# A change to a kernel

A Trainium2 kernel in raw Bass. Each change is traced through the code before it is run; then its result is given, and at the end why.

## The inputs

From the reference program:

~~~python
kernel_name = 'mk_seq_postln_d1_jaxref_r4_386a6e'
_drawn_inputs = setup_inputs
def setup_inputs(seed: int=0):
    np.random.seed(seed)
    _w = jnp.asarray
    def _L0_attn_setup():
        import jax, jax.numpy as jnp
        import numpy as np
        B, N, D = (2, 1024, 512)
        H, DH, W = (8, 128, 128)
        SCALE = 8.0
        def _l2norm(t):
            return t / jnp.maximum(jnp.linalg.norm(t, axis=-1, keepdims=True), 1e-12)
        key = jax.random.key(seed)
        ks = jax.random.split(key, 5)
        return {'x': jax.random.normal(ks[0], (B, N, D), jnp.float32), 'Wq': jax.random.normal(ks[1], (H * DH, D), jnp.float32) * 0.02, 'Wkv': jax.random.normal(ks[2], (2 * H * DH, D), jnp.float32) * 0.02, 'q_scale': jnp.ones((DH,), jnp.float32), 'k_scale': jnp.ones((DH,), jnp.float32), 'Wg': jax.random.normal(ks[3], (H, D), jnp.float32) * 0.02, 'bg': jnp.zeros((H,), jnp.float32), 'Wo': jax.random.normal(ks[4], (D, H * DH), jnp.float32) * 0.02}
    _L0_attn_in = _L0_attn_setup()
    def _L0_ffn_setup():
        import jax, jax.numpy as jnp
        import numpy as np
        B, S, DIM = (2, 512, 512)
        INTER = 256
        E = 8
        K = 2
        N_SHARED = 1
        ROUTE_SCALE = 1.0
        key = jax.random.key(seed)
        ks = jax.random.split(key, 8)
        s_in = 1.0 / np.sqrt(DIM)
        s_hid = 1.0 / np.sqrt(INTER)
        return {'x': jax.random.normal(ks[0], (B, S, DIM), dtype=jnp.float32), 'gate_w': jax.random.normal(ks[1], (E, DIM), dtype=jnp.float32) * s_in, 'w1': jax.random.normal(ks[2], (E, INTER, DIM), dtype=jnp.float32) * s_in, 'w2': jax.random.normal(ks[3], (E, DIM, INTER), dtype=jnp.float32) * s_hid, 'w3': jax.random.normal(ks[4], (E, INTER, DIM), dtype=jnp.float32) * s_in, 'ws1': jax.random.normal(ks[5], (N_SHARED * INTER, DIM), dtype=jnp.float32) * s_in, 'ws2': jax.random.normal(ks[6], (DIM, N_SHARED * INTER), dtype=jnp.float32) * s_hid, 'ws3': jax.random.normal(ks[7], (N_SHARED * INTER, DIM), dtype=jnp.float32) * s_in}
    _L0_ffn_in = _L0_ffn_setup()
    _d = {'L0_attn_x': _L0_attn_in['x'], 'L0_attn_Wq': _L0_attn_in['Wq'], 'L0_attn_Wkv': _L0_attn_in['Wkv'], 'L0_attn_q_scale': _L0_attn_in['q_scale'], 'L0_attn_k_scale': _L0_attn_in['k_scale'], 'L0_attn_Wg': _L0_attn_in['Wg'], 'L0_attn_bg': _L0_attn_in['bg'], 'L0_attn_Wo': _L0_attn_in['Wo'], 'L0_ffn_gate_w': _L0_ffn_in['gate_w'], 'L0_ffn_w1': _L0_ffn_in['w1'], 'L0_ffn_w2': _L0_ffn_in['w2'], 'L0_ffn_w3': _L0_ffn_in['w3'], 'L0_ffn_ws1': _L0_ffn_in['ws1'], 'L0_ffn_ws2': _L0_ffn_in['ws2'], 'L0_ffn_ws3': _L0_ffn_in['ws3']}
    _x0 = _d['L0_attn_x']
    _d['L0_attn_x'] = jax.random.normal(jax.random.fold_in(jax.random.key(seed), 1), (4, 1024, 512), dtype=_x0.dtype)
    del _x0
    return _d
def setup_inputs(seed=0):
    import zlib
    import numpy as np
    out = dict(_drawn_inputs(seed))
    spreads = {'L0_attn_q_scale': (1.0, 0.6), 'L0_attn_k_scale': (1.0, 0.6), 'L0_attn_bg': (0.0, 0.8)}
    factors = {'L0_attn_Wq': 2.705, 'L0_attn_Wg': 5.837}
    for name, (base, spread) in spreads.items():
        noise = np.random.default_rng([zlib.crc32(name.encode()), seed]).standard_normal(out[name].shape)
        drawn = base * np.exp(spread * noise) if base else spread * noise
        out[name] = jnp.asarray(drawn.astype(out[name].dtype))
    for name, factor in factors.items():
        out[name] = (out[name] * factor).astype(out[name].dtype)
    return out
~~~

## The kernel

This version passes the check below. Parts that the changes do not touch are left out, as marked.

~~~python
from contextlib import ExitStack
import concourse.bass as bass
from concourse import mybir
ALU = mybir.AluOpType
ACT = mybir.ActivationFunctionType
F32 = mybir.dt.float32
F32R = mybir.dt.float32r
U32 = mybir.dt.uint32
I32 = mybir.dt.int32
AX_X = mybir.AxisListType.X
P = 128
D = 512
DC = D // P
H = 8
T = 4096
NT = T // P
# ... lines 17 to 19 left out
I = 256
# ... lines 21 to 23 left out
GRP = 512
HPG = GRP // P
NX = (2 * T + E * (P - 1)) // P
NX += NX % 2
S1 = 22
POOL_SPLITS = 2
NQ = NX + NT
NSC = 2 * NT
def block_kernel(nc, x, xT, wqkvT, woT, wgT, bg, qs, ks, gateT, w13T, w2T, out):
    x2_d = nc.dram_tensor("x2_d", [T, D], F32, kind="Internal").ap()
    slot_d = nc.dram_tensor("slot_d", [NX * P, 2], F32, kind="Internal").ap()
    eo_d = nc.dram_tensor("eo_d", [2 * T + NX * P, D], F32, kind="Internal").ap()
    z_d = nc.dram_tensor("z_d", [T, D], F32, kind="Internal").ap()
    with ExitStack() as ctx:
        def sem(name):
            return ctx.enter_context(nc.semaphore(name))
        def sbuf(stack, name, shape, dt=F32):
            return stack.enter_context(nc.sbuf_tensor(name, shape, dt))
        bank = [ctx.enter_context(nc.psum_tensor(f"bank{i}", [P, GRP], F32)) for i in range(8)]
        psA, psS, psT, psO, psY = bank[0:2], bank[2:4], bank[4:6], bank[6], bank[7]
# ... lines 44 to 47 left out
        bn6 = sbuf(ctx, "bn6", [P, 6])
# ... lines 49 to 57 left out
        sa = ExitStack()
        wh = sbuf(sa, "wh", [P, DC, 3 * H * P], F32R)
        wl = sbuf(sa, "wl", [P, DC, 3 * H * P], F32R)
        sw = ExitStack()
        passing = sbuf(sw, "passing", [P, 4, DC, GRP])
        sw.close()
        woh = sbuf(sa, "woh", [P, H, D], F32R)
        wol = sbuf(sa, "wol", [P, H, D], F32R)
# ... lines 66 to 76 left out
        xr = sbuf(sa, "xr", [P, 2, D])
# ... lines 78 to 102 left out
        sa.close()
        sb = ExitStack()
        s3 = ExitStack()
        ga = sbuf(s3, "ga", [P, 2, 2, D])
        gb = sbuf(s3, "gb", [P, 2, 2, D])
        zl = sbuf(s3, "zl", [P, 2, 2, D])
        oo = sbuf(s3, "oo", [P, 2, D])
        ve2 = sbuf(s3, "ve2", [P, 2])
        mv2 = sbuf(s3, "mv2", [P, 2, 2, 2])
        rs2 = sbuf(s3, "rs2", [P, 2, 2])
        nm2 = sbuf(s3, "nm2", [P, 2, 2])
        s3.close()
        s1 = ExitStack()
        wide_t = [sbuf(s1, f"r{n}", [P, NT, E]) for n in range(7)]
        r_m = sbuf(s1, "r_m", [P, NT])
        rev = sbuf(s1, "rev", [P, NT, E])
        tri = sbuf(s1, "tri", [P, P])
        ones = sbuf(s1, "ones", [P, P])
        carry = sbuf(s1, "carry", [P, E, NT])
        tot = sbuf(s1, "tot", [P, E, NT])
        inc = sbuf(s1, "inc", [P, E, NT])
        small = sbuf(s1, "small", [P, 6, E])
        small_i = sbuf(s1, "small_i", [P, 2, E], I32)
        jx = sbuf(s1, "jx", [P, NX, E])
        used = 4 * (11 * NT * E + NT + 2 * P + 8 * E + NX * E)
        sbuf(s1, "to_the_last_two_experts", [P, ((E - 2) * IC * GRP * 4 - used) // 4])
        fs = sbuf(s1, "fs", [P, DC, GRP])
        s1.close()
        w2e = sbuf(sb, "w2e", [P, E, IC, GRP])
        sh13h = sbuf(sb, "sh13h", [P, DC, GRP], F32R)
        sh13l = sbuf(sb, "sh13l", [P, DC, GRP], F32R)
        sh2 = sbuf(sb, "sh2", [P, IC, GRP])
        bx = sbuf(sb, "bx", [P, 2, D])
        bh = sbuf(sb, "bh", [P, 2, DC, P], F32R)
        bl = sbuf(sb, "bl", [P, 2, DC, P], F32R)
        gg = sbuf(sb, "gg", [P, 2, I])
        gT = sbuf(sb, "gT", [P, 2, IC, P])
        eo = sbuf(sb, "eo", [P, 2, D])
# ... lines 141 to 146 stand in the diff
        wg_in = sem("wg_in")
        small_in = sem("small_in")
        consts = sem("consts")
        kv_clear = sem("kv_clear")
        ident0 = sem("ident0")
        w_in = [sem(f"w_in{i}") for i in range(6)]
        w_hi = sem("w_hi")
        w_lo = sem("w_lo")
        wg_split = sem("wg_split")
        qks_s = sem("qks_s")
        xt_in = [sem(f"xt_in{i}") for i in range(2)]
        xr_in = [sem(f"xr_in{i}") for i in range(2)]
        x_hi = sem("x_hi")
        x_lo = sem("x_lo")
        proj = sem("proj")
        sq_s = sem("sq_s")
        ss_s = sem("ss_s")
        ssmax_s = sem("ssmax_s")
        rn_s = sem("rn_s")
        scaled = sem("scaled")
        z_half = sem("z_half")
        z_read = sem("z_read")
        ez_s = sem("ez_s")
        v_s = sem("v_s")
        tr_s = sem("tr_s")
        trev = sem("trev")
        sim_s = sem("sim_s")
        mask_s = sem("mask_s")
        masked = sem("masked")
        nmx_s = sem("nmx_s")
# ... lines 177 to 191 left out
        x2_s = sem("x2_s")
        x2t_s = sem("x2t_s")
        x2_hi = sem("x2_hi")
        x2_lo = sem("x2_lo")
        lg_s = sem("lg_s")
        lg_read = sem("lg_read")
        x2_out = [sem(f"x2_out{i}") for i in range(2)]
        rt = sem("rt")
        rt_exp = sem("rt_exp")
        tok0 = sem("tok0")
        tok_zero = sem("tok_zero")
        b_const = sem("b_const")
        counts = sem("counts")
        slots_s = sem("slots_s")
        scat = sem("scat")
        tok_in = sem("tok_in")
        tok_turned = sem("tok_turned")
        idx_s = sem("idx_s")
        fs_in = sem("fs_in")
        f_hi = sem("f_hi")
        f_lo = sem("f_lo")
        sh2_in = sem("sh2_in")
        w2_in = sem("w2_in")
        bx_in = [sem(f"bx_in{i}") for i in range(2)]
        bxg_in = [sem(f"bxg_in{i}") for i in range(2)]
        idxc_s = sem("idxc_s")
        dstc_s = sem("dstc_s")
        tx_s = sem("tx_s")
        bx_hi = sem("bx_hi")
# ... lines 221 to 226 stand in the diff
        tg_s = sem("tg_s")
        gt_s = sem("gt_s")
        eo_s = sem("eo_s")
        res_s2 = sem("res_s2")
        wres_s = sem("wres_s")
        eo_out = [sem(f"eo_out{i}") for i in range(2)]
        exo_out = [sem(f"exo_out{i}") for i in range(2)]
        g_in = [sem(f"g_in{i}") for i in range(2)]
        z_in = [sem(f"z_in{i}") for i in range(2)]
        y_s = sem("y_s")
        fbn = sem("fbn")
        fmv = sem("fmv")
        fve = sem("fve")
        frs = sem("frs")
        fnm = sem("fnm")
        o_s = sem("o_s")
        o_out = [sem(f"o_out{i}") for i in range(2)]
        turns = {e.engine: sem(f"turns{n}") for n, e in enumerate((nc.sync, nc.gpsimd, nc.vector, nc.tensor))}
        block = ctx.enter_context(nc.Block())
        PROJ = ["q0", "z", "k0", "q1", "k1", "v0", "v1"]
        QKV_COLS = {"q0": 0, "k0": H * P, "q1": GRP, "k1": H * P + GRP, "v0": 2 * H * P, "v1": 2 * H * P + GRP}
        PROJ_QK = ["q0", "k0", "q1", "k1"]
        W_LOADS = ["q0", "k0", "q1", "k1", "v0", "v1"]
        def projected(s, name):
            return 7 * s + PROJ.index(name) + 1
        NW = 8
        def in_steps(eng, step):
            for s in range(4):
                step(s, s % 2)
# ... lines 256 to 261 left out
        def settled(eng):
            eng.sem_inc(turns[eng.engine], 1)
        def stages(s, middle):
            return (middle or s < NT), (middle or 1 <= s <= NT), (middle or 2 <= s <= NT + 1), (middle or s >= 3)
        def kind(q):
            return None if q < 0 or q >= NQ else "ex" if S1 <= q < S1 + NX else "sh"
        def row(q, q0):
            return q - S1 if kind(q0) == "ex" else q if q0 < S1 else q - NX
        def shape_of(q):
            return ([kind(q + k) for k in range(-4, 4)], min(q, 8), q < 2 * E, q < 2 * E - 2,
                    max(-12, q - S1) if q < S1 else 0, max(0, min(q - S1 - NX, 5)))
        def taken(q, q0):
            return (res_s2 if kind(q0) == "sh" else wres_s), row(q, q0) + 1
        def stored(q, q0):
            n = row(q, q0) - q0 % 2 if kind(q0) == "sh" else row(q, q0) - q0 % 2
            return (eo_out if kind(q0) == "sh" else exo_out)[q0 % 2], 8 * n + 16
        def tile_steps(eng, step):
            q = 0
            while q < NQ:
                n = 1
                while q + 2 * n < NQ and all(shape_of(q + k) == shape_of(q + 2 * n + k) for k in range(2)):
                    n += 1
                if n > 1:
                    with eng.Fori(q // 2, q // 2 + n) as i:
                        step(2 * i, q, i)
                        step(2 * i + 1, q + 1, i)
                else:
                    step(q, q, q // 2)
                    step(q + 1, q + 1, q // 2)
                q += 2 * n
            step(NQ, NQ, NQ // 2)
        PAIRS = NT // 2
        FIRST = S1 + NX
# ... lines 295 to 300 stand in the diff
            eng.wait_ge(lg_read, NT)
            for q in x2_out:
                eng.wait_ge(q, 16 * NT // 2)
        @block.sync
        def _(sp):
            sp.dma_start(xt[:, 0, :, :], xT[:, 0:P].rearrange("(c p) n -> p c n", p=P)).then_inc(xt_in[0], 16)
            for n in range(NW):
                if n >= 6:
                    sp.wait_ge(w_lo, n - 5)
                if n < 6:
                    c0 = [0, H * P, GRP, H * P + GRP, 2 * H * P, 2 * H * P + GRP][n]
                    src = wqkvT[:, c0:c0 + GRP].rearrange("(c p) n -> p c n", p=P)
                else:
                    src = woT[(n - 6) * HPG * P:(n - 5) * HPG * P, :].rearrange("(c p) n -> p c n", p=P)
                sp.dma_start(stage[n % 6], src).then_inc(w_in[n % 6], 16)
            def weights(e, n, part):
                if part == 0 and not (isinstance(n, int) and n == 0):
                    sp.wait_ge(f_lo, n)
                    settled(sp)
                c = slice(part * DC // 2, (part + 1) * DC // 2)
                src = w13T[bass.ds(e, 1), :, :].rearrange("a (c p) n -> p (a c) n", p=P)
                sp.dma_start(fs[:, c, :], src[:, c, :]).then_inc(fs_in, 16)
            def load(q, q0):
                sp.dma_start(bx[:, q0 % 2, :], x2_d[bass.ds(row(q, q0) * P, P), :]).then_inc(bx_in[q0 % 2], 16)
            def load_residual(q, q0):
                if q0 >= 2:
                    sp.wait_ge(*stored(q - 2, q0 - 2))
                    settled(sp)
                sp.dma_start(eo[:, q0 % 2, :], x2_d[bass.ds(row(q, q0) * P, P), :]).then_inc(res_in[q0 % 2], 16)
            def step(s, par, middle=False):
# ... lines 331 to 342 left out
                if middle or s + 1 < NT:
                    if middle or s >= 1:
                        sp.wait_ge(x_lo, s)
                        settled(sp)
                    sp.dma_start(xt[:, 1 - par, :, :],
                                 xT[:, bass.ds((s + 1) * P, P)].rearrange("(c p) n -> p c n", p=P))\
                      .then_inc(xt_in[1 - par], 16)
                if out_on:
                    w = s - 2
                    sp.wait_ge(x2_s, w + 1)
                    settled(sp)
                    sp.dma_start(x2_d[bass.ds(w * P, P), :], xr[:, par, :]).then_inc(x2_out[par], 16)
                if proj_on:
                    if middle or s >= 2:
                        sp.wait_ge(x2_out[par], 16 * (s // 2) if not middle else 8 * (s - par))
                        settled(sp)
                        sp.wait_ge(x2t_s, s - 1)
                        settled(sp)
                    sp.dma_start(xr[:, par, :], x[bass.ds(s * P, P), :]).then_inc(xr_in[par], 16)
            in_steps(sp, step)
            phase_a_over(sp)
            for part in range(2):
                weights(0, 1, part)
            def combine(c, c0):
                b = c0 % 2
                if c0 < PAIRS:
                    if c0 >= 2:
                        sp.wait_ge(y_s, 2 * c - 2)
                        settled(sp)
                    for dst, src in ((ga, eo_d), (gb, eo_d[T:2 * T, :])):
                        sp.dma_start(dst[:, b, :, :],
                                     src[bass.ds(c * 2 * P, 2 * P), :].rearrange("(t p) n -> p t n", p=P))\
                          .then_inc(g_in[b], 16)
                if c0 >= 2:
                    for k in range(2):
# ... lines 378 to 384 stand in the diff
            def step(q, q0, half):
                par = q0 % 2
                if kind(q0 + 2) == "sh":
                    sp.wait_ge(tx_s, q + 1)
                    settled(sp)
# ... lines 390 to 397 stand in the diff
                    e = q0 - (S1 - 9)
                    if e == 0:
                        sp.wait_ge(slots_s, 1)
                    if e == E - 2:
                        sp.wait_ge(f_lo, E + 1)
                    sp.dma_start(w2e[:, e, :, :], w2T[e, :, :].rearrange("(c p) n -> p c n", p=P)).then_inc(w2_in, 16)
                if q0 == FIRST + 1:
                    for i in range(2):
                        sp.wait_ge(exo_out[i], 16 * NX // 2)
                    sp.wait_ge(eo_s, FIRST)
# ... lines 408 to 414 stand in the diff
                      .then_inc(eo_out[1 - par], 16)
                if q0 == S1 - 4:
                    sp.wait_ge(scat, 16 * NSC)
# ... lines 418 to 424 stand in the diff
                sp.wait_ge(q, 16 * NT // 2)
        @block.gpsimd
        def _(pool):
            def split_x(s, par, first=False):
                pool.wait_ge(xt_in[par], 8 * (s - par) + 16)
                if not first:
                    pool.wait_ge(proj, 7 * (s - 1))
                settled(pool)
                pool.tensor_copy(xh[:, par, :, :], xt[:, par, :, :]).then_inc(x_hi, 1)
                pool.wait_ge(x_hi, s + 1)
                pool.tensor_tensor(xl[:, par, :, :], xt[:, par, :, :], xh[:, par, :, :].bitcast(F32), ALU.subtract)\
                    .then_inc(x_lo, 1)
            split_x(0, 0, first=True)
            pool.memset(ident[:, :], 0.0).then_inc(ident0, 1)
            pool.memset(nhalf[:, :], -0.5).then_inc(consts, 1)
            pool.memset(mask[:, :, :, :], 0.0).then_inc(ident0, 1)
            pool.memset(prevm[:, :], 0.0).then_inc(ident0, 1)
            pool.memset(flag[:, :], 0.0).then_inc(ident0, 1)
            pool.iota(rec[:, :, :, 0], pattern=[[P, NT], [T, 2]], base=0, channel_multiplier=1,
                      allow_small_or_imprecise_dtypes=True).then_inc(consts, 1)
            empty = slot_f[:, :, :].rearrange("p a j -> p (a j)").rearrange("p (j a) -> p j a", a=2)
            pool.iota(empty[:, :, 0], pattern=[[1, NX]], base=2 * T, channel_multiplier=NX,
                      allow_small_or_imprecise_dtypes=True).then_inc(tok0, 1)
            pool.memset(empty[:, :, 1], 0.0).then_inc(tok0, 1)
            pool.wait_ge(tok0, 2)
            pool.dma_start(slot_d.rearrange("(p j) a -> p j a", p=P), empty).then_inc(tok_zero, 16)
            pool.wait_ge(ident0, 4)
            pool.affine_select(out=ident[:, :], in_=ident[:, :], compare_op=ALU.not_equal, fill=1.0, base=0,
                               pattern=[[-1, P]], channel_multiplier=1).then_inc(consts, 1)
            for slot in range(2):
# ... lines 455 to 482 left out
            def normalise(u, g):
                pool.wait_ge(gs_s, 2 * u + g + 1)
                pool.wait_ge(exp_s, 2 * u + g + 1)
                pool.tensor_tensor(pp[:, g * HPG:(g + 1) * HPG, :], pp[:, g * HPG:(g + 1) * HPG, :],
                                   gs[:, g * HPG:(g + 1) * HPG].unsqueeze(2).to_broadcast([P, HPG, 2 * P]),
# ... lines 488 to 511 left out
            in_steps(pool, step)
            phase_a_over(pool)
            def scatter_records():
                pool.wait_ge(tok_zero, 16)
                pool.wait_ge(slots_s, 1)
                for i in range(NT):
                    for k in range(2):
                        pool.indirect_dma_start(out=slot_d,
                                                out_offset=bass.IndirectOffsetOnAxis(slot_u[:, k, i:i + 1], 0),
                                                in_=rec[:, i, k, :], in_offset=None).then_inc(scat, 16)
            def gather(q, q0):
                par = q0 % 2
                pool.wait_ge(tx_s, q - 1)
                settled(pool)
                pool.tensor_copy(idxc[:, par, :], idx_u[:, bass.ds(row(q, q0), 1)]).then_inc(idxc_s, 1)
                pool.wait_ge(idxc_s, row(q, q0) + 1)
                settled(pool)
                pool.indirect_dma_start(out=bx[:, par, :], out_offset=None, in_=x2_d,
                                        in_offset=bass.IndirectOffsetOnAxis(idxc[:, par, :], 0)).then_inc(bxg_in[par], 16)
            def scatter_results(q, q0):
                par = q0 % 2
                if q0 >= S1 + 2:
                    pool.wait_ge(*stored(q - 2, q0 - 2))
                    settled(pool)
                pool.tensor_copy(dstc[:, par, :], dst_u[:, bass.ds(row(q, q0), 1)]).then_inc(dstc_s, 1)
                pool.wait_ge(*taken(q, q0))
                settled(pool)
                pool.wait_ge(dstc_s, row(q, q0) + 1)
                settled(pool)
                pool.indirect_dma_start(out=eo_d, out_offset=bass.IndirectOffsetOnAxis(dstc[:, par, :], 0),
                                        in_=eo[:, par, :], in_offset=None).then_inc(exo_out[par], 16)
            def combine(c, c0):
                if 1 <= c0 <= PAIRS:
                    pool.wait_ge(fve, c)
                    pool.tensor_tensor(rs2[:, 1 - c0 % 2, :], ve2[:, :], nhalf[:, 0:2], ALU.pow).then_inc(frs, 1)
            def step(q, q0, half):
                if q0 % 2 and q0 < 2 * POOL_SPLITS:
                    e = bass.ds(half, 1)
                    pool.wait_ge(f_hi, half + 2)
                    settled(pool)
                    pool.tensor_tensor(w13l[:, e, :, :].rearrange("p a c n -> p (a c) n"), fs[:, :, :],
                                       w13h[:, e, :, :].rearrange("p a c n -> p (a c) n").bitcast(F32),
                                       ALU.subtract).then_inc(f_lo, 1)
                if q0 == 2 * POOL_SPLITS:
                    scatter_records()
                if kind(q0 + 3) == "ex":
                    if q0 + 3 == S1:
                        pool.wait_ge(idx_s, 1)
                    gather(q + 3, q0 + 3)
                if q0 >= 1 and kind(q0 - 1) == "ex":
                    scatter_results(q - 1, q0 - 1)
                if combining(q0):
                    combine(q - FIRST - 1, q0 - FIRST - 1)
            tile_steps(pool, step)
            for c in LATER:
                combine(c, c)
        @block.scalar
        def _(act):
            act.dma_start(wgs[:, 0, :, :], wgT.rearrange("(c p) n -> p c n", p=P)).then_inc(wg_in, 16)
            act.dma_start(wgs[:, 1, :, :], gateT.rearrange("(c p) n -> p c n", p=P)).then_inc(wg_in, 16)
            act.dma_start(bgb[:, :], bg.partition_broadcast(P)).then_inc(small_in, 16)
            act.dma_start(qks[:, :], qs.rearrange("(p a) -> p a", a=1)).then_inc(small_in, 16)
            act.dma_start(ksc[:, :], ks.rearrange("(p a) -> p a", a=1)).then_inc(small_in, 16)
            def weight_high(n):
                act.wait_ge(w_in[n % 6], 16 * (n // 6 + 1))
                if n < 6:
                    c0 = QKV_COLS[W_LOADS[n]]
                    dst = wh[:, :, c0:c0 + GRP]
# ... lines 580 to 590 left out
            def split_b(q, q0):
                par = q0 % 2
                act.wait_ge(tx_s, q + 1)
                if q0 >= 2:
                    act.wait_ge(h_s, q - 1)
                act.activation(bh[:, par, :, :], bank[par][:, :], ACT.Copy).then_inc(bx_hi, 1)
# ... lines 597 to 611 left out
            def exps(u, g):
                act.wait_ge(nmx_s, 2 * u + g + 1)
                for h in range(g * HPG, (g + 1) * HPG):
                    ins = act.activation(pp[:, h, :], pp[:, h, :], ACT.Exp, bias=nmx[:, h:h + 1],
# ... lines 616 to 660 left out
                if attn_on:
                    p_T(u, 0, u_first)
                    o_high(u, 0, u_first)
                if proj_on and not first:
                    v_copy(s, 0, par, attn_on)
                if attn_on:
                    p_T(u, 1, False)
                    o_high(u, 1, u_first)
                if not middle and s == NT:
                    split_w(sh13h[:, :, :], 0)
                    split_b(0, 0)
                if out_on:
                    act.wait_ge(x2t_s, w + 1)
                    if middle or w >= 1:
                        act.wait_ge(lg_s, w)
                    act.activation(x2h[:, :, :], psT[0][:, :], ACT.Copy).then_inc(x2_hi, 1)
                if proj_on:
                    v_copy(s, 1, par, attn_on)
                    act.wait_ge(z_read, s + 1)
                    if attn_on:
                        act.wait_ge(gden_s, 2 * s)
                    act.activation(ez[:, :], zb[:, :], ACT.Exp, scale=-1.0).then_inc(ez_s, 1)
            in_steps(act, step)
            phase_a_over(act)
            act.wait_ge(rt, 3)
            act.activation(wide_t[1][:, :, :], wide_t[0][:, :, :], ACT.Exp).then_inc(rt_exp, 1)
            def combine(c, c0):
                if 2 <= c0 <= PAIRS + 1:
                    b = c0 % 2
                    act.wait_ge(fnm, c - 1)
# ... lines 691 to 697 stand in the diff
                if q0 + 1 < NQ:
                    split_b(q + 1, q0 + 1)
                if q0 >= 1:
                    act.wait_ge(tg_s, q)
                    if q0 >= 3:
                        act.wait_ge(eo_s, q - 2)
                    act.activation(gT[:, 1 - par, :, :], bank[4 + 1 - par][:, 0:I], ACT.Copy).then_inc(gt_s, 1)
                if q0 < NQ:
                    act.wait_ge(h_s, q + 1)
                    if q0 >= 2:
                        act.wait_ge(tg_s, q - 1)
                    act.activation(gg[:, par, :], bank[2 + par][:, 0:I], ACT.Silu).then_inc(sil_s, 1)
                if q0 >= 1 and kind(q0 - 1) == "ex":
                    act.wait_ge(eo_s, q)
                    act.wait_ge(*stored(q - 3, q0 - 3))
                    act.activation(eo[:, 1 - par, :], bank[6 + 1 - par][:, :], ACT.Copy,
                                   scale=slot_w[:, bass.ds(row(q - 1, q0 - 1), 1)]).then_inc(wres_s, 1)
                if par and q0 < 2 * E:
                    split_w(w13h[:, bass.ds(half, 1), :, :].rearrange("p a c n -> p (a c) n"), half + 1)
                if combining(q0):
                    combine(q - FIRST - 1, q0 - FIRST - 1)
            tile_steps(act, step)
            for c in LATER:
                combine(c, c)
        @block.tensor
        def _(pe):
            def turn_tokens(q, q0):
                par = q0 % 2
                landed = bxg_in if kind(q0) == "ex" else bx_in
                pe.wait_ge(landed[par], 8 * (row(q, q0) - par) + 16)
                if q0 >= 2:
                    pe.wait_ge(bx_lo, q - 1)
                for c in range(DC):
                    mm = pe.transpose(bank[par][:, c * P:(c + 1) * P], bx[:, par, c * P:(c + 1) * P], ident[:, :])
                mm.then_inc(tx_s, 1)
            def expert_at(j):
                settled(pe)
                return nc.values_load(expert_of[0:1, bass.ds(j, 1)], engines=[mybir.EngineType.PE], min_val=0,
                                      max_val=E - 1, skip_runtime_bounds_check_because="it is a count cut off at E - 1")
            def hidden(q, q0):
# ... lines 738 to 743 left out
                if q0 == S1:
                    pe.wait_ge(f_lo, U)
                if kind(q0) == "ex":
                    e = expert_at(row(q, q0))
                    hi, lo = (w[:, bass.ds(e, 1), :, :].rearrange("p a c n -> p (a c) n") for w in (w13h, w13l))
                else:
                    hi, lo = sh13h[:, :, :], sh13l[:, :, :]
                for c in range(DC):
                    for k, (a, b) in enumerate(((bh, hi), (bh, lo), (bl, hi))):
                        mm = pe.matmul(bank[2 + par][:, :], a[:, par, c, :], b[:, c, :], start=(c == 0 and k == 0),
                                       stop=(c == DC - 1 and k == 2))
                mm.then_inc(h_s, 1)
            def turn_g(q, q0):
# ... lines 757 to 760 left out
                for m in range(IC):
                    mm = pe.transpose(bank[4 + par][:, m * P:(m + 1) * P], gg[:, par, m * P:(m + 1) * P], ident[:, :])
                mm.then_inc(tg_s, 1)
            def expert_out(q, q0):
# ... lines 765 to 772 left out
                if q0 == S1:
                    pe.wait_ge(w2_in, 16 * E)
                if kind(q0) == "ex":
                    w2 = w2e[:, bass.ds(expert_at(row(q, q0)), 1), :, :].rearrange("p a c n -> p (a c) n")
                else:
                    w2 = sh2[:, :, :]
                for m in range(IC):
                    mm = pe.matmul(bank[6 + par][:, :], gT[:, par, m, :], w2[:, m, :], start=(m == 0), stop=(m == IC - 1))
                mm.then_inc(eo_s, 1)
            def count_choices():
                pe.wait_ge(b_const, 7)
                pe.wait_ge(rt, M_STEP)
                for n, sums in enumerate((tri, ones)):
                    pe.matmul(bank[7][:, n * NT * E:(n + 1) * NT * E], sums[:, :],
# ... lines 787 to 948 left out
            def step(q, q0, half):
                if q0 == S1 - 3:
                    pe.wait_ge(tok_in, 16)
                    pe.wait_ge(gt_s, S1 - 4)
                    for n in range(2):
                        pe.transpose(bank[SLOT_BANK][:, I + n * NX:I + (n + 1) * NX], slot_t[:, :, n], ident[0:NX, 0:NX])\
                          .then_inc(tok_turned, 1)
                if q0 + 1 < NQ:
# ... lines 957 to 959 left out
                if 1 <= q0 < NQ:
# ... lines 961 to 967 left out
        def _(dve):
            dve.memset(vv[:, 1, :, :], 0.0).then_inc(kv_clear, 1)
            def weight_low(n):
                dve.wait_ge(w_hi, n + 1)
                if n < 6:
                    c0 = QKV_COLS[W_LOADS[n]]
                    hi, lo = wh[:, :, c0:c0 + GRP], wl[:, :, c0:c0 + GRP]
# ... lines 975 to 988 left out
            def split_b(q, q0):
                par = q0 % 2
                dve.wait_ge(bx_hi, q + 1)
                dve.tensor_tensor(bl[:, par, :, :].rearrange("p c n -> p (c n)"), bank[par][:, :],
                                  bh[:, par, :, :].rearrange("p c n -> p (c n)").bitcast(F32), ALU.subtract)\
                   .then_inc(bx_lo, 1)
            def sums(s, j, first=False):
# ... lines 996 to 999 left out
                dve.tensor_reduce(ssum[:, :], sq[:, :].rearrange("p (h d) -> p h d", d=P), AX_X, ALU.add)\
# ... lines 1001 to 1005 left out
            def scale(s, j, attn_on):
# ... lines 1007 to 1010 left out
                dve.tensor_tensor(qkn[:, j, :].rearrange("p (h d) -> p h d", d=P),
                                  psA[j % 2][:, :].rearrange("p (h d) -> p h d", d=P),
                                  rnorm[:, :].unsqueeze(2).to_broadcast([P, HPG, P]), ALU.mult).then_inc(scaled, 1)
            def mask_max(u, g, upar, first):
                for b in range(2):
# ... lines 1016 to 1019 left out
                    settled(dve)
                    for hh in range(2):
                        h = g * HPG + 2 * b + hh
                        dve.tensor_tensor_reduce(
                            pp[:, h, :], psS[b][:, hh * 2 * P:(hh + 1) * 2 * P],
                            mask[:, upar, :, :].rearrange("p k j -> p (k j)"), 1.0, -3e38, ALU.add, ALU.max,
# ... lines 1026 to 1029 left out
            def gate_scale(u, g, first):
# ... lines 1031 to 1034 left out
                dve.scalar_tensor_tensor(out=gden[:, c], in0=ez[:, c], scalar=1.0, in1=esum[:, c],
                                         op0=ALU.add, op1=ALU.mult).then_inc(gden_s, 1)
# ... lines 1037 to 1045 left out
            def add_gate(s, first=False):
# ... lines 1047 to 1049 left out
                dve.tensor_tensor(zt8[:, :], psA[1][:, 0:H], bgb[:, :], ALU.add).then_inc(z_half, 1)
                dve.wait_ge(z_half, s + 1)
                dve.tensor_tensor(zb[:, :], psA[1][:, H:2 * H], zt8[:, :], ALU.add).then_inc(z_read, 1)
# ... lines 1053 to 1065 left out
            def layernorm_stats(src, n, bn, m, v, prev):
                dve.bn_stats(bn6[:, :], src).then_inc(bn, 1)
                dve.wait_ge(bn, n + 1)
                settled(dve)
                dve.bn_aggr(mv[:, :], bn6[:, :]).then_inc(m, 1)
# ... lines 1071 to 1073 left out
                dve.tensor_scalar(vareps[:, :], mv[:, 1:2], EPS, None, ALU.add).then_inc(v, 1)
            def step(s, par, middle=False):
# ... lines 1076 to 1086 left out
                if route_on:
                    dve.wait_ge(lg_s, s - 2)
                    dve.tensor_copy(logits[:, bass.ds(s - 3, 1), :], psA[1][:, 2 * E:4 * E].unsqueeze(1))\
# ... lines 1090 to 1095 left out
                if out_on:
                    dve.wait_ge(wo_s, w + 1)
                    dve.wait_ge(xr_in[par], 8 * (w - par) + 16)
                    dve.tensor_tensor(xr[:, par, :], psY[:, :], xr[:, par, :], ALU.add).then_inc(res_s, 1)
# ... lines 1100 to 1140 left out
            def per_tile(ap):
                return ap.unsqueeze(2).to_broadcast(wide)
            chained(dve.tensor_tensor(shifted, logits[:, :, 0:E], logits[:, :, E:2 * E], ALU.add))
# ... lines 1144 to 1146 left out
            chained(dve.tensor_reduce(r_m[:, :], scores_e, AX_X, ALU.add))
# ... lines 1148 to 1150 left out
            for k, chosen in enumerate((first_e, second_e)):
# ... lines 1152 to 1156 left out
                if k == 0:
                    chained(dve.scalar_tensor_tensor(out=left, in0=chosen, scalar=-2.0, in1=scores_e,
                                                     op0=ALU.mult, op1=ALU.add))
            chained(dve.tensor_tensor(both_e, first_e, second_e, ALU.add))
            assert route_step[0] == M_STEP
            for k, chosen in enumerate((first_e, second_e)):
                chained(dve.tensor_tensor(work, scores_e, chosen, ALU.mult))
                chained(dve.tensor_reduce(rec[:, :, k, 1], work, AX_X, ALU.add))
# ... lines 1165 to 1167 left out
            def count_runs():
                dve.wait_ge(counts, 2)
                chained(dve.tensor_copy(before, bank[7][:, 0:NT * E].rearrange("p (t e) -> p t e", e=E)))
                chained(dve.tensor_copy(tot[:, :, :], bank[7][:, NT * E:2 * NT * E].rearrange("p (t e) -> p e t", e=E)))
                dve.sem_inc(cnt_read, 1)
                chained(dve.tensor_tensor_scan(flat(inc), flat(carry), flat(tot), 0.0, ALU.mult, ALU.add))
                chained(dve.tensor_tensor(tot[:, :, :], inc[:, :, :], tot[:, :, :], ALU.subtract))
            def place_runs():
                chained(dve.tensor_scalar(small_i[:, 0, :], inc[:, :, NT - 1], float(P - 1), None, ALU.add))
                chained(dve.tensor_scalar(small_i[:, 1, :], small_i[:, 0, :], 7, None, ALU.arith_shift_right))
                chained(dve.tensor_copy(small[:, 0, :], small_i[:, 1, :]))
                chained(dve.tensor_tensor_scan(small[:, 1, :], ones[:, 0:E], small[:, 0, :], 0.0, ALU.mult, ALU.add))
                chained(dve.tensor_tensor(small[:, 2, :], small[:, 1, :], small[:, 0, :], ALU.subtract))
                chained(dve.tensor_scalar(small[:, 3, :], small[:, 2, :], float(P), None, ALU.mult))
            def place_tokens():
                chained(dve.tensor_tensor(work, before, tot[:, :, :].rearrange("p e t -> p t e"), ALU.add))
                chained(dve.tensor_tensor(work, work, small[:, 3, :].unsqueeze(1).to_broadcast(wide), ALU.add))
                for k, chosen in enumerate((first_e, second_e)):
                    chained(dve.tensor_tensor(left, work, chosen, ALU.mult))
                    chained(dve.tensor_reduce(r_m[:, :], left, AX_X, ALU.add))
                    chained(dve.tensor_copy(slot_u[:, k, :], r_m[:, :]))
            def place_experts():
                chained(dve.tensor_tensor(jx[:, :, :], jx[:, :, :], small[:, 1, :].unsqueeze(1).to_broadcast([P, NX, E]),
                                          ALU.is_ge))
                dve.wait_ge(tok_zero, 16)
                chained(dve.tensor_reduce(slot_f[:, 0, :], jx[:, :, :], AX_X, ALU.add))
                chained(dve.tensor_scalar(expert_of[:, :], slot_f[:, 0, :], float(E - 1), None, ALU.min))
                dve.sem_inc(slots_s, 1)
            def slot_contents():
                dve.wait_ge(tok_turned, 2)
                chained(dve.tensor_copy(slot_f[:, 0, :], bank[SLOT_BANK][:, I:I + NX]))
                chained(dve.tensor_copy(slot_w[:, :], bank[SLOT_BANK][:, I + NX:I + 2 * NX]))
                chained(dve.tensor_copy(dst_u[:, :], slot_f[:, 0, :]))
                chained(dve.tensor_scalar(slot_f[:, 1, :], slot_f[:, 0, :], float(T), float(T), ALU.is_ge, ALU.mult))
                chained(dve.tensor_tensor(slot_f[:, 0, :], slot_f[:, 0, :], slot_f[:, 1, :], ALU.subtract))
                chained(dve.tensor_scalar(idx_u[:, :], slot_f[:, 0, :], float(T - 1), None, ALU.min))
                dve.sem_inc(idx_s, 1)
            def total(c, c0):
                b = c0 % 2
# ... lines 1207 to 1220 stand in the diff
                dve.wait_ge(fmv, 2 * c + 2)
                if c0 > 0:
                    dve.wait_ge(frs, c)
                dve.tensor_scalar(ve2[:, :], mv2[:, b, :, 1], EPS, None, ALU.add).then_inc(fve, 1)
            def mean_share(c, c0):
                b = c0 % 2
                dve.wait_ge(frs, c + 1)
                if c0 >= 2:
                    dve.wait_ge(o_s, 2 * c - 2)
                dve.scalar_tensor_tensor(out=nm2[:, b, :], in0=mv2[:, b, :, 0], scalar=-1.0, in1=rs2[:, b, :],
                                         op0=ALU.mult, op1=ALU.mult).then_inc(fnm, 1)
            def combine(c, c0):
                if 2 <= c0 <= PAIRS + 1:
                    mean_share(c - 2, c0 - 2)
                if 1 <= c0 <= PAIRS:
                    total(c - 1, c0 - 1)
            def step(q, q0, half):
                par = q0 % 2
                if q0 == S1 - 3:
                    slot_contents()
                if q0 + 1 < NQ:
                    split_b(q + 1, q0 + 1)
                if q0 < NQ:
                    dve.wait_ge(sil_s, q + 1)
                    dve.tensor_tensor(gg[:, par, :], bank[2 + par][:, I:2 * I], gg[:, par, :], ALU.mult)\
                       .then_inc(g_s, 1)
                if q0 == 1:
                    count_runs()
                if q0 == 2:
                    place_runs()
                if q0 == 3:
                    place_tokens()
                if q0 == 4:
# ... lines 1254 to 1262 stand in the diff
                            w13h[:, e, :, :].rearrange("p a c n -> p (a c) n"), half + 1)
                if combining(q0):
                    combine(q - FIRST - 1, q0 - FIRST - 1)
            tile_steps(dve, step)
            for c in LATER:
                combine(c, c)
def in_steps_dve(dve, step, mask, prevm, flag, masked, mask_s):
    def set_mask(s, i, first=False):
        if not first:
            dve.wait_ge(masked, 8 * (s - 1))
        dve.tensor_scalar(mask[:, 0, 1, :], prevm[:, :], flag[:, bass.ds(i, 1)], None, ALU.add).then_inc(mask_s, 1)
        dve.wait_ge(mask_s, i + 1)
    for s in range(4):
        if s % 2:
            set_mask(s, s // 2, first=(s == 1))
        step(s, s % 2)
    with dve.Fori(2, NT // 2) as i:
        step(2 * i, 0, middle=True)
        set_mask(2 * i + 1, i)
        step(2 * i + 1, 1, middle=True)
    step(NT, 0)
    step(NT + 1, 1)
    step(NT + 2, 0)
_INS = ["x", "xT", "wqkvT", "woT", "wgT", "bg", "qs", "ks", "gateT", "w13T", "w2T"]
def kernel(**inputs):
    import numpy as _np
    import concourse.bacc as _bacc
    from concourse import mybir as _mybir
    from concourse.bass_utils import run_bass_kernel_spmd as _run
    a = {k: _np.asarray(v) for k, v in inputs.items()}
    x = a["L0_attn_x"].reshape(T, D)
# ... lines 1294 to 1311 left out
    for name in _INS:
        arr = _np.ascontiguousarray(laid[name])
        arrays[f"in_{name}"] = arr
        args.append(nc.dram_tensor(f"in_{name}", arr.shape, _mybir.dt.from_np(arr.dtype), kind="ExternalInput").ap())
    out = nc.dram_tensor("out_0", (T, D), F32, kind="ExternalOutput").ap()
# ... lines 1317 to 1319 left out
~~~

## The check

Each version is built for the chip and then run in the instruction-level simulator with its race detector on. The run must end, and the outputs must be finite and agree with the reference within bounds. A version can fail by a data race, a semaphore race, a deadlock, NaN or inf, wrong values, a read of memory that it has not written, or a refusal by the build. The simulator fills memory that was never written with NaN and refuses most reads of bytes that still belong to an earlier tile.

## Change 1, to the kernel above

~~~diff
--- before.py
+++ after.py
@@ -141,6 +141,9 @@
         idxc = sbuf(sb, "idxc", [P, 2, 1], U32)
         dstc = sbuf(sb, "dstc", [P, 2, 1], U32)
         slot_t = sbuf(sb, "slot_t", [NX, P, 2])
+        s4 = ExitStack()
+        zs = sbuf(s4, "zs", [P, NT - S1, D])
+        s4.close()
         w13h = sbuf(sb, "w13h", [P, E, DC, GRP], F32R)
         w13l = sbuf(sb, "w13l", [P, E, DC, GRP], F32R)
         sb.close()
@@ -221,6 +224,7 @@
         bx_lo = sem("bx_lo")
         h_s = sem("h_s")
         res_in = [sem(f"res_in{i}") for i in range(2)]
+        zs_in = [sem(f"zs_in{i}") for i in range(2)]
         cnt_read = sem("cnt_read")
         sil_s = sem("sil_s")
         g_s = sem("g_s")
@@ -295,6 +299,9 @@
         LATER = range(NQ - FIRST - 1, PAIRS + 2)
         SLOT_BANK = 4 + (S1 - 3) % 2
         M_STEP = 19
+        ZS_PARTS = ((0, 4), (4, NT - S1))
+        def z_of(c, c0):
+            return zl[:, c0 % 2, :, :] if c0 < S1 // 2 else zs[:, 2 * c0 - S1:2 * c0 - S1 + 2, :]
         def combining(q0):
             return FIRST + 1 <= q0 < NQ
         def phase_a_over(eng):
@@ -378,7 +385,7 @@
                         sp.wait_ge(o_s, 2 * (c - 2) + k + 1)
                         settled(sp)
                         sp.dma_start(out[bass.ds((2 * (c - 2) + k) * P, P), :], oo[:, k, :]).then_inc(o_out[k], 16)
-                if c0 < PAIRS:
+                if c0 < S1 // 2:
                     sp.dma_start(zl[:, b, :, :],
                                  z_d[bass.ds(c * 2 * P, 2 * P), :].rearrange("(t p) n -> p t n", p=P))\
                       .then_inc(z_in[b], 16)
@@ -390,8 +397,14 @@
                     load(q + 2, q0 + 2)
                 if par and 2 <= q0 < 2 * E:
                     weights(half, half + 1, 1)
-                if 2 <= q0 < NQ and kind(q0) == "sh":
+                if 2 <= q0 < S1:
                     load_residual(q, q0)
+                if q0 in (FIRST, FIRST + 1):
+                    if q0 == FIRST:
+                        sp.wait_ge(h_s, FIRST)
+                    a, b = ZS_PARTS[q0 - FIRST]
+                    sp.dma_start(zs[:, a:b, :], x2_d[(S1 + a) * P:(S1 + b) * P, :].rearrange("(t p) n -> p t n", p=P))\
+                      .then_inc(zs_in[q0 - FIRST], 16)
                 if not par and 2 <= q0 < 2 * E:
                     weights(half, half + 1, 0)
                 if S1 - 9 <= q0 < S1 - 1:
@@ -408,7 +421,7 @@
                 if combining(q0):
                     assert 2 * (q0 - FIRST) <= S1
                     combine(q - FIRST - 1, q0 - FIRST - 1)
-                if q0 >= 1 and kind(q0 - 1) == "sh":
+                if 1 <= q0 <= S1:
                     sp.wait_ge(*taken(q - 1, q0 - 1))
                     settled(sp)
                     sp.dma_start(z_d[bass.ds(row(q - 1, q0 - 1) * P, P), :], eo[:, 1 - par, :])\
@@ -418,7 +431,7 @@
                     sp.dma_start(slot_t[:, :, :], slot_d.rearrange("(j p) a -> j p a", p=P)).then_inc(tok_in, 16)
             tile_steps(sp, step)
             for q in eo_out:
-                sp.wait_ge(q, 16 * NT // 2)
+                sp.wait_ge(q, 16 * S1 // 2)
             for c in LATER:
                 combine(c, c)
             for q in o_out:
@@ -691,7 +704,7 @@
                     for k in range(2):
                         if c0 >= 3:
                             act.wait_ge(o_out[k], 16 * (c - 2))
-                        act.activation(oo[:, k, :], zl[:, b, k, :], ACT.Identity, bias=nm2[:, b, k:k + 1],
+                        act.activation(oo[:, k, :], z_of(c - 2, c0 - 2)[:, k, :], ACT.Identity, bias=nm2[:, b, k:k + 1],
                                        scale=rs2[:, b, k:k + 1]).then_inc(o_s, 1)
             def step(q, q0, half):
                 par = q0 % 2
@@ -1207,14 +1220,18 @@
                 dve.wait_ge(g_in[b], 16 * (c - b) + 32)
                 dve.tensor_tensor(ga[:, b, :, :], ga[:, b, :, :], gb[:, b, :, :], ALU.add).then_inc(y_s, 1)
                 dve.wait_ge(y_s, 2 * c + 1)
-                dve.wait_ge(z_in[b], 8 * (c - b) + 16)
-                dve.tensor_tensor(zl[:, b, :, :], zl[:, b, :, :], ga[:, b, :, :], ALU.add).then_inc(y_s, 1)
+                z = z_of(c, c0)
+                if c0 < S1 // 2:
+                    dve.wait_ge(z_in[b], 8 * (c - b) + 16)
+                else:
+                    dve.wait_ge(res_s2, 2 * c + 2)
+                dve.tensor_tensor(z, z, ga[:, b, :, :], ALU.add).then_inc(y_s, 1)
                 dve.wait_ge(y_s, 2 * c + 2)
                 for k in range(2):
                     n = 2 * c + k
                     if c0 > 0 or k > 0:
                         dve.wait_ge(fmv, n)
-                    dve.bn_stats(bn6[:, :], zl[:, b, k, :]).then_inc(fbn, 1)
+                    dve.bn_stats(bn6[:, :], z[:, k, :]).then_inc(fbn, 1)
                     dve.wait_ge(fbn, n + 1)
                     settled(dve)
                     dve.bn_aggr(mv2[:, b, k, :], bn6[:, :]).then_inc(fmv, 1)
@@ -1254,9 +1271,16 @@
                     place_experts()
                 if q0 >= 1 and kind(q0 - 1) == "sh":
                     dve.wait_ge(eo_s, q)
-                    dve.wait_ge(res_in[1 - par], 8 * (row(q - 1, q0 - 1) - (1 - par)) + 16)
-                    dve.tensor_tensor(eo[:, 1 - par, :], bank[6 + 1 - par][:, :], eo[:, 1 - par, :], ALU.add)\
-                       .then_inc(res_s2, 1)
+                    if q0 <= S1:
+                        dve.wait_ge(res_in[1 - par], 8 * (row(q - 1, q0 - 1) - (1 - par)) + 16)
+                        on = eo[:, 1 - par:2 - par, :]
+                    else:
+                        if q0 == FIRST + 1:
+                            dve.wait_ge(zs_in[0], 16)
+                        if q0 == FIRST + 1 + ZS_PARTS[1][0]:
+                            dve.wait_ge(zs_in[1], 16)
+                        on = zs[:, bass.ds(q - 1 - FIRST, 1), :]
+                    dve.tensor_tensor(on, bank[6 + 1 - par][:, :].unsqueeze(1), on, ALU.add).then_inc(res_s2, 1)
                 if par and 2 * POOL_SPLITS < q0 < 2 * E:
                     e = bass.ds(half, 1)
                     split_w(w13l[:, e, :, :].rearrange("p a c n -> p (a c) n"),
~~~

### Trace

1. Hunks in order.
 - `zs` [P, NT - S1, D] F32 is opened on `s4` and closed just before `w13h`.
 - Semaphores `zs_in[0..1]` are added.
 - `ZS_PARTS` and `z_of` are added.
 - The sync engine's z_d reload is cut to `c0 < S1 // 2`.
 - `load_residual` is cut to `2 <= q0 < S1`, and two x2_d loads into `zs` appear at FIRST and FIRST + 1.
 - The z_d store is cut to `1 <= q0 <= S1`.
 - The final eo_out wait becomes 16 * S1 // 2.
 - The scalar engine's Identity reads `z_of`.
 - `total` uses `z`, with a res_s2 wait for late pairs.
 - The residual add writes `zs` for late shared tiles, through 3-D operands.

2. Constants. T = 4096 and NT = 32. The line defining E is left out; expert indices 0..7 come from `S1 - 9 <= q0 < S1 - 1`, so E = 8. NX = (8192 + 8*127)//128 = 71, raised to 72. FIRST = 94, NQ = 104, PAIRS = 16, LATER = 9..17. `zs` has 10 tiles of 2 KiB, so 20 KiB. `w13h` is 8*4*512*4 = 64 KiB and starts at the same address, so `zs` lies wholly inside it and the peak does not grow.

3. Can the load into `zs` overwrite weights in use? Expert tiles are 22..93. `hidden` ends with `mm.then_inc(h_s, 1)`, once per tile, so `sp.wait_ge(h_s, FIRST)` = 94 is met only after tile 93. The Trainium skill's TensorE page says matmuls complete in program order, so every read of `w13h` is over. Tiles 94..103 take `sh13h` and `sh13l`. The splits that read or wrote `w13h` belong to q0 < 16 and precede `pe.wait_ge(f_lo, U)` at S1; U's definition is left out, but the sync engine itself waits `f_lo, E + 1` before the last w2e loads. The second load, at 95, follows the same wait on one sequencer.

4. Can that wait deadlock? At step 94 the sync engine has already waited for tx_s of tile 94 and issued the load of tile 96. Hidden 93 depends on a gather by the pool engine and on splits, none of which waits for anything issued after this point. The vector engine first needs `zs_in[0]` at step 95, for tile 94. The part-2 load is issued before the exo_out waits at FIRST + 1. No cycle is visible.

5. Contents and indices. Part 0 loads x2 rows (22..25)*128 into zs 0..3; part 1 loads 26..31 into 4..9. The add at step q uses `bass.ds(q - 1 - FIRST, 1)`: step 95 gives 0, step 99 gives 4, step 104 gives 9. `zs_in[1]` is awaited at FIRST + 1 + 4 = 99, exactly where index 4 is first touched. Each semaphore receives one DMA of 16 and is awaited at 16, so no partial count can satisfy it.

6. Do loops hide any of these equalities? `tile_steps` folds pairs only when `shape_of` matches. Term min(q - 94, 5) gives (0,1), (2,3), (4,5), (5,5) for pairs 94, 96, 98, 100. Pair 102 differs from 100 because kind(q + 3) is None. So every tail step is unrolled. In the first section, max(-12, q - 22) and min(q, 8) separate the pairs likewise: pair 8 has (-12,-12), pair 10 has (-12,-11). The middle loop is all "ex", where the q0 <= S1 branches do not apply.

7. Removed waits. Old `load_residual` on tiles 94 and later waited on `stored`, which also kept stores to z_d ahead of reloads. Is any reload now loose? Steps 2..21 still wait for stores of tiles 0..19. In the tile steps combine reaches c0 = 103 - 95 = 8, tiles 16 and 17. LATER's c0 = 9 needs 18 and 19; c0 = 10 needs 20 and 21, and before LATER both eo_out semaphores are awaited at 176 = 11*16, the full count for 22 tiles. Covered. Rows 22..31 of z_d are neither written nor read now.

8. The slots of `eo`. Tile 21's store is at q0 = 22, inside `1 <= q0 <= S1`. The scalar engine's writes of tiles 22 and 23 wait on stored(20) and stored(21): 8*20 + 16 = 176 on each semaphore. Those are reached. No later shared tile uses `eo`, so the scatters of tiles 92 and 93 can read it undisturbed.

9. PSUM release. The lines of `expert_out` that wait for a bank are left out. The add still increments res_s2 once for every shared tile, so any count taken by `taken` keeps its meaning: tile 94 has row 22, count 23. The operand is `bank[...].unsqueeze(1)`, [P, 1, 512], against `eo[:, 1 - par:2 - par, :]` or a one-tile `zs` slice of equal shape. One input is PSUM, within the PSUM page's limit of one tensor input; the output is SBUF.

10. `total` for late pairs. c0 = 11 gives zs 0:2, c0 = 15 gives 8:10; `2*c0 - S1` agrees with row - 22. `wait_ge(res_s2, 2 * c + 2)` for c = 11 asks for 24, meaning rows 22 and 23 are added; for c = 15 it asks for 32, the full total. All are reached, because pairs 11..15 run only in LATER after step 104. Same-engine visibility, which the VectorE page says needs a wait, is thus covered. `bn_stats` follows the y_s wait at 2c + 2.

11. Scalar reader. `z_of(c - 2, c0 - 2)` has the same parity as `b` and covers c0 - 2 = 0..15. The `fnm` wait comes after the second y_s step and the statistics, so the data is final. No DMA refills `zs`. For `zl`, the last reload is c0 = 10, still after the o_s waits of pair 8 in `combine`. z_in waits now occur only for c0 < 11, matching the increments.

12. Are the x2_d bytes ready for `zs`? `phase_a_over(sp)` waits for both x2_out totals before any of this. Two semaphores are added against the 256 on the core, of which some are reserved; some declarations are left out, but the printed ones leave room.

13. Weighing. The riskiest access is the first load of `zs` over expert weights; `sp.wait_ge(h_s, FIRST)` closes it, and the zs_in and res_s2 waits close the uses. No fault was found in the printed lines; the residual risk sits in the omitted tensor-engine waits, whose semaphore counts have not changed. A pass is forecast.

Verdict before the run: it passes the check (chance of passing: 88 in 100).

### Result

The version failed with a data race.

~~~text
RaceCondition: Single-core race (core 0)
WRITE(rs2) without proper synchronization with prior op READ(rs2) which is Activation instruction #1259, but this WRITE is only synchronized with Activation instructions through #1258.
Prior Instruction I-2335 : ACT Activation wait:S[o_out0]>=144 out=[dt.float32@oo_set:[[1024, 128], [1, 512]]] in=[dt.float32@zl_set+1024:[[2048, 128], [1, 512]], dt.float32@nm2_set+2:[[4, 128], [1, 1]], dt.float32@rs2_set+2:[[4, 128], [1, 1]], 0] func=ActivationFunctionType.Identity  update:S[o_s]++1
Current Instruction I-1342 :  PL TensorTensor wait:S[fve]>=12 out=[dt.float32@rs2_set+2:[[4, 128], [1, 2]]] in=[dt.float32@ve2_set:[[2, 128], [1, 2]], dt.float32@nhalf_set:[[4, 128], [1, 2]]] op=AluOpType.pow  update:S[frs]++1
~~~

## Trying a fix

The scalar engine's Identity #1259 (`o_out0` >= 144, c = 11, pair 9) reads `rs2` at offset 2; Pool's pow with `fve` >= 12 (pair 11) rewrites that half. Formerly `total` waited for `z_in` of pair 11, whose load followed the sync engine's waits for both `o_s` counts of pair 9. The change cuts that reload at `c0 < S1 // 2` and substitutes `dve.wait_ge(res_s2, 2 * c + 2)`, which says nothing of Identity reads. The `g_in` loads are issued before those `o_s` waits, so they prove only pair 8, ending at #1258. The repair must supply `o_s` >= 2 * c - 2, 20 for pair 11. Pool could wait itself; `total` is where the order was lost, and its else branch mends pairs 11 to 15 alike.

~~~diff
--- before.py
+++ after.py
@@ -1226,4 +1226,5 @@
                 else:
                     dve.wait_ge(res_s2, 2 * c + 2)
+                    dve.wait_ge(o_s, 2 * c - 2)
                 dve.tensor_tensor(z, z, ga[:, b, :, :], ALU.add).then_inc(y_s, 1)
                 dve.wait_ge(y_s, 2 * c + 2)
~~~

Pool's pow waits for `fve`, which `total` now raises only after both Identity reads of pair c - 2. No cycle is seen: those reads need `mean_share(c - 2)`, one `combine` earlier on the vector engine, and `o_out` of older stores. Only the scalar engine raises `o_s`, so later increments are ordered. `nm2` has its own `o_s` wait, and `ve2` waits for `frs`. The remaining risk is a second fault behind this one, in left-out lines; a pass is likely. Chance of passing: 90 in 100.

The patched version passed the check.

The run confirms that the added `o_s` wait removes the reported race with no deadlock or wrong values in the simulator; the patched version was not run on a chip. The wait cures the fault by restoring the lost order. It also orders work that does not need it: only Pool's pow needs that order, yet the add into `z` and the statistics of pairs 11 to 15 wait too. Pool's `combine`, before the pow, is the narrower place.

## Why change 1 failed

Rewriting a two-slot operand needs an order after the last read of that slot. For `rs2` it had come only indirectly, through the completion of the `zl` load. On a chip, the Trainium skill's architecture page says engines run in parallel and synchronise only through semaphores. A scalar engine delayed by `o_out` could therefore scale pair 9 with pair 11's factor (not run).

The trace in hindsight. Step 7 went wrong. Headed "Removed waits", it asked only whether any z_d reload was loose and answered "Covered". That answer holds for `z_d`, but the step leaves out the `z_in` waits that pairs 11 to 15 lose. Step 10 then accepted `wait_ge(res_s2, 2 * c + 2)` because the summands were ready, without asking what else `z_in` had implied. Step 11 followed the scalar reader's data and the reuse of `zl`, but not its `scale=rs2[:, b, k:k + 1]` operand.

The printed pool `combine` shows a two-slot write with only `pool.wait_ge(fve, c)`. Tracing that wait back through `mean_share` on the vector engine stops one pair short of the slot's last reader. Step 13's "No fault was found" thus rested on an incomplete search, and its residual risk, the omitted tensor-engine waits, is not where the fault was. The counts 176, `res_s2` 24 and 32, and the `zs` indices 0, 4 and 9 stand on recount.

To carry over. When a change drops a DMA load and its completion wait, list the semaphore waits that the issuing engine made before that load. For each buffer that is rewritten downstream, with one slot or several, check that some remaining order still puts the last read of a slot before its next write.
